# A change to a kernel

A Trainium2 kernel in Tile. Each change is traced through the code before it is run; then its result is given, and at the end why.

## The inputs

From the reference program:

~~~python
kernel_name = 'mk_gnn_preln_d1_gnn_r8_ca77dd'
_drawn_inputs = setup_inputs
def setup_inputs(seed: int=0):
    np.random.seed(seed)
    _w = jnp.asarray
    def _rec_inputs():
        import jax
        import jax.numpy as jnp
        _gk = jax.random.key(seed)
        x = -0.000202 + 1 * jax.random.normal(jax.random.fold_in(_gk, 1), (6250, 128), jnp.float32)
        src = jax.random.randint(jax.random.fold_in(_gk, 2), (200000,), 0, 6250, jnp.int32)
        dst = jnp.minimum((6250 * jax.random.uniform(jax.random.fold_in(_gk, 3), (200000,)) ** 2.0).astype(jnp.int32), 49999)
        _o = jnp.argsort(dst, stable=True)
        src = src[_o]
        dst = dst[_o]
        edge_attr_20 = jax.random.uniform(jax.random.fold_in(_gk, 11), (200000, 20), jnp.float32, 0.0, 1)
        edge_weight1 = jax.random.uniform(jax.random.fold_in(_gk, 13), (200000, 1), jnp.float32, 0.0, 1)
        return (x, src, dst, edge_attr_20, edge_weight1)
    x, src, dst, edge_attr_20, edge_weight1 = _rec_inputs()
    def _L0_gnn_setup():
        import jax, jax.numpy as jnp
        import numpy as np
        N_ATOMS = 6250
        N_PAIRS = 200000
        F = 128
        NF = 128
        RBF = 20
        LOG2 = float(np.log(2.0))
        def shifted_softplus(x):
            return jax.nn.softplus(x) - LOG2
        key = jax.random.key(seed)
        ks = jax.random.split(key, 12)
        inv = lambda n: 1.0 / np.sqrt(n)
        return {'atomic_embedding': jax.random.normal(ks[0], (N_ATOMS, F), jnp.float32), 'pair_indices': jax.random.randint(ks[1], (2, N_PAIRS), 0, N_ATOMS, jnp.int32), 'f_ij': jax.random.uniform(ks[2], (N_PAIRS, RBF), jnp.float32), 'f_ij_cutoff': jax.random.uniform(ks[3], (N_PAIRS, 1), jnp.float32), 'W_in': jax.random.normal(ks[4], (F, NF), jnp.float32) * inv(F), 'W_f1': jax.random.normal(ks[5], (RBF, NF), jnp.float32) * inv(RBF), 'b_f1': jnp.zeros((NF,), jnp.float32), 'W_f2': jax.random.normal(ks[6], (NF, NF), jnp.float32) * inv(NF), 'b_f2': jnp.zeros((NF,), jnp.float32), 'W_o1': jax.random.normal(ks[7], (NF, F), jnp.float32) * inv(NF), 'b_o1': jnp.zeros((F,), jnp.float32), 'W_o2': jax.random.normal(ks[8], (F, F), jnp.float32) * inv(F), 'b_o2': jnp.zeros((F,), jnp.float32)}
    _L0_gnn_all = _L0_gnn_setup()
    _L0_gnn_in = {k: v for k, v in _L0_gnn_all.items() if k in ('W_in', 'W_f1', 'b_f1', 'W_f2', 'b_f2', 'W_o1', 'b_o1', 'W_o2', 'b_o2')}
    del _L0_gnn_all
    return {'x': x, 'src': src, 'dst': dst, 'edge_attr_20': edge_attr_20, 'edge_weight1': edge_weight1, 'L0_gnn_W_in': _L0_gnn_in['W_in'], 'L0_gnn_W_f1': _L0_gnn_in['W_f1'], 'L0_gnn_b_f1': _L0_gnn_in['b_f1'], 'L0_gnn_W_f2': _L0_gnn_in['W_f2'], 'L0_gnn_b_f2': _L0_gnn_in['b_f2'], 'L0_gnn_W_o1': _L0_gnn_in['W_o1'], 'L0_gnn_b_o1': _L0_gnn_in['b_o1'], 'L0_gnn_W_o2': _L0_gnn_in['W_o2'], 'L0_gnn_b_o2': _L0_gnn_in['b_o2']}
def setup_inputs(seed=0):
    import zlib
    import numpy as np
    out = dict(_drawn_inputs(seed))
    spreads = {'L0_gnn_b_f1': (0.0, 0.1),
     'L0_gnn_b_f2': (0.0, 0.1),
     'L0_gnn_b_o1': (0.0, 0.1),
     'L0_gnn_b_o2': (0.0, 0.1)}
    factors = {}
    for name, (base, spread) in spreads.items():
        noise = np.random.default_rng([zlib.crc32(name.encode()), seed]).standard_normal(out[name].shape)
        drawn = base * np.exp(spread * noise) if base else spread * noise
        out[name] = jnp.asarray(drawn.astype(out[name].dtype))
    for name, factor in factors.items():
        out[name] = (out[name] * factor).astype(out[name].dtype)
    return out
~~~

## The kernel

This version passes the check below. Parts that the changes do not touch are left out, as marked.

~~~python
from contextlib import ExitStack
import concourse.bass as bass
import concourse.tile as tile
from concourse import mybir
from concourse._compat import with_exitstack
F32 = mybir.dt.float32
BF16 = mybir.dt.bfloat16
I32 = mybir.dt.int32
I16 = mybir.dt.int16
F16 = mybir.dt.float16
AF = mybir.ActivationFunctionType
ALU = mybir.AluOpType
AX = mybir.AxisListType
PSUM = bass.MemoryType.PSUM
DRAM = bass.MemoryType.DRAM
SP = mybir.EngineType.SP
EPS = 1e-5
P = 128
SC = 1024
SEG = 512
GRP = 16
CAP = 32
# ... lines 23 to 29 stand in the diff
RLAST = 2
RKQ = 8
ULAG = 7
AT = {
    "pm": (1, "D2"), "rem1": (2, "DM"), "rem2": (2, "DR"), "ext": (2, "AX"), "p0": (3, "PE2"), "p1": (3, "PE2"),
    "p2": (4, "PE1"), "p3": (4, "PE1"), "o0": (4, "A0"), "o1": (4, "A0"), "o2": (5, "L"), "o3": (5, "A0"), "rg0": (4, "A1"), "rg1": (5, "A1"),
    "over_pe": (1, "PE1"), "over_out": (1, "PE1"), "over_idx": (5, "DM"), "over_dg": (6, "L"), "over_row": (6, "PE2"),
    "over_eq": (1, "D0"), "over_sum": (8, "PE2"), "over_copy": (1, "A0"), "over_ji": (2, "DM"), "over_int": (3, "AX"),
    "so0": (-4, "D2"), "so1": (-2, "D2"), "so2": (-1, "DR"), "evac": (1, "DM"), "unit": (0, "PE2"), "rk_group": (-6, "DR"),
    "rk_local": (-2, "D2"), "rk_count": (-5, "PE2"), "rk_own": (-4, "D0"), "rk_over": (-2, "PE2"), "rk_slot": (-1, "D1"),
    "stat": (-1, "DR"), "rs0": (0, "AX"), "norm": (0, "D2"), "tp": (1, "PE2"), "relu": (2, "AE"), "mm": (2, "PE1"),
    "x1": (3, "L"), "rm": (3, "D0"), "x2": (3, "A2"), "x3": (4, "DR"), "fmax": (-4, "D2"), "f1": (0, "A1"),
    "f2": (0, "D2"), "f3": (1, "A2"), "f4": (1, "D2"), "l_eq": (1, "DM"), "l_count": (2, "PE2"), "l_dup": (1, "D0"),
    "l_scan": (1, "D1"), "l_before": (1, "PE2"), "l_index": (1, "D0"), "l_id": (2, "DR"), "l_place": (4, "PE2"),
    "l_take": (1, "D0"), "l_dg": (0, "AE"), "l_same": (1, "D0"), "l_sum": (1, "PE2"), "l_copy": (1, "L"),
    "l_ji": (1, "DM"), "l_int": (4, "L"),
}
UCLASS = 0
LSHIFT = 0
MAGIC = 12582912.0
BIG = 1024
SW = 16
LEARLY = 12
LLAG = 12
LASTLAG = 5
LCAP = 7
LZERO = (9, 11, 13, 41)
PW = 387
MW = 388
PREP_GAP = 9
TAIL_AHEAD = 5
WIN = 21
WSEG = 256
HB = 64
NR = 3 * WIN
NACC = 4
FPARTS = ((0, 3), (3, 2), (5, 1))
CQ = 16
EARLY_N = 256
ZMAX = 60.0
@with_exitstack
def tile_gnn(ctx: ExitStack, tc: tile.TileContext, x, fB, cT, srcT, srcr, srci, dstr, win_, wf1, wf2, bias, bo1c, wo1,
             wo2, consts, ident, cmap, out, n_edges):
    nc = tc.nc
    N = out.shape[0]
    NP = x.shape[0]
    NB, RB, BE = fB.shape
    EP = NB * BE
    KF = 6 * RB
    K1 = KF + 3
    FE = RB * BE // P
    NSC = EP // SC
    HALF = NSC // 2
    spread = big(NSC)
    NCH = -(-n_edges // P)
    NQ = -(-NCH // 4)
    NPT = NP // P
    groups = node_groups(NP)
    tgroups = [(g * 512, min(4, (NP - g * 512) // P)) for g in range(-(-NP // 512))]
    NG = len(groups)
    caps = base_caps(NP, NSC)
    ACC_R = NP + P
    GN = NP // GRP
    ZR = 10 if ACC_R % 10 == 0 else 1
    ZEARLY = 3
    K1_END, K2_END, K3_END = 0, 12, 100
    Z2, Z3 = [0, 1, 1, 2, 2, 3, 3, 3, 3, 3], range(14, 44, 3)
    mpq = sorted_quads(NQ)
    mpi = {q: n for n, q in enumerate(mpq)}
    rounds = unit_rounds(mpq)
    uslots = unit_slots(rounds)
    units = {i for us in uslots for i in us}
    mbufs = [max(len(qs) + sum(q > qs[-1] and q + 4 <= us[2 * j + 1] for q in mpq) for qs, us in zip(rounds, uslots))
             for j in range(2)]
    splain = [q for q in range(NQ) if q not in mpi]
    plain = {q: n for n, q in enumerate(splain)}
    NS = len(splain)
    SR = -(-NS // 2)
    LB, LE = listed(NS) if spread else (0, 0)
    CE = min(128, EP // P) if spread else EP // P
# ... lines 110 to 131 left out
    wk = edge.enter_context(tc.tile_pool(name="wk", bufs=2))
    sp_ = edge.enter_context(tc.tile_pool(name="sp", bufs=4))
    ps = edge.enter_context(tc.tile_pool(name="ps", bufs=2, space=PSUM))
# ... lines 135 to 163 left out
    iotw = cp.tile([P, GN // 2 + SLOTS], F16, name="iot")
    iot = iotw[:, GN // 2:]
# ... lines 166 to 244 left out
        hps = ps.tile([P, 4, P], F32, tag="B", name="hps", bufs=4)
# ... lines 246 to 255 left out
        xps = ps.tile([P, 4, P], F32, tag="B", name="xps", bufs=4)
# ... lines 257 to 384 left out
        t = ps.tile([P, 512], F32, tag="B", name="lcnt", bufs=4)
# ... lines 386 to 407 left out
        t = ps.tile([P, 512], F32, tag="B", name="lpre", bufs=4)
# ... lines 409 to 419 left out
        nc.vector.tensor_scalar(bad, row, float(P), None, op0=ALU.is_gt)
# ... lines 421 to 443 left out
        t = ps.tile([P, 512], F32, tag="B", name="lid", bufs=4)
# ... lines 445 to 457 left out
    def l_start(j):
        mp["L", j] = {"so": idl[:, j:j + 1]}
# ... lines 460 to 468 left out
        t = ps.tile([P, 512], F32, tag="B", name="lsum", bufs=4)
# ... lines 470 to 522 left out
            pp = ps.tile([P, 2, 256], F32, tag="B", name="pp", bufs=4)
# ... lines 524 to 573 left out
    def rank_group(r):
        qs = mpq[RKQ * r:RKQ * r + RKQ]
        nc4 = 4 * len(qs)
        srcf = wk.tile([P, 4 * RKQ], F32, tag="srcf", name="srcf", bufs=1)
        o = 4 * (NS + RKQ * r)
        nc.vector.tensor_scalar(srcf[:, :nc4], srcT_sb[:, o:o + nc4], float(GN // 2), None, op0=ALU.subtract)
        srcf = srcf[:, :nc4]
        cnt = wk.tile([P, 4 * RKQ], F32, tag="cnt", name="cnt", bufs=1)[:, :nc4]
        nc.vector.tensor_scalar(cnt, srcf, 1.0 / GN, 0.5 / GN, op0=ALU.mult, op1=ALU.add)
# ... lines 583 to 587 left out
        rk[r] = {"G": G[:, :nc4], "n": nc4, "qs": qs, "srcf": srcf, "cnt": cnt}
    def rank_local(r):
        nc4 = rk[r]["n"]
        ext = exts[r % 2]
        nc.vector.scalar_tensor_tensor(ext[:, :nc4, 1], rk[r]["cnt"], float(-GN), rk[r]["srcf"], op0=ALU.mult,
# ... lines 593 to 612 left out
        t = ps.tile([P, 512], F32, tag="B", name="rkp", bufs=4)
# ... lines 614 to 618 left out
        nc.vector.tensor_reduce(rank, rk[r]["ps"][:, :n * GRP].rearrange("p (x g) -> p x g", g=GRP), axis=AX.X,
                                op=ALU.max)
# ... lines 621 to 624 left out
        t = ps.tile([P, 512], F32, tag="B", name="rko", bufs=4)
# ... lines 626 to 657 left out
        pt = mp[q]["pt"]
        a = pt[:, :, (k - 1) * P:k * P]
        nc.vector.tensor_tensor(pt[:, :, k * P:(k + 1) * P], a, high(a), op=ALU.subtract)
        if k == 2:
            del st[q]
    def part_ext(q):
        r, j = divmod(mpi[q], RKQ)
        nc.scalar.copy(mp[q]["pt"][:, :, 3 * P:MW], rk[r]["ext"][:, 4 * j:4 * j + 4])
    def permute(q, k):
        h, s = divmod(k, 2)
        t = ps.tile([P, 512], F32, tag="B", name="pq", bufs=4)
        for c in (2 * h, 2 * h + 1):
            nc.tensor.matmul(t[:, :MW], mp[q]["pm"][:, c, s * P:(s + 1) * P], high(mp[q]["pt"][:, c:c + 1, :MW])[:, 0],
                             start=(c == 2 * h), stop=(c == 2 * h + 1))
        mp[q]["q", k] = t
    def perm_out(q, k):
        h, s = divmod(k, 2)
        if s == 0:
            mp[q]["sg", h] = wk.tile([P, 2, MW], BF16, tag="eq", name="sg", bufs=3)
        nc.scalar.copy(mp[q]["sg", h][:, s], mp[q].pop(("q", k))[:, :MW])
    def regroup(q, h):
        sg = mp[q].pop(("sg", h))
        for j in range(2):
            if h == 0:
                mp[q]["ms", j] = wk.tile([P, 2, MW], BF16, tag=f"ms{j}", name="mst", bufs=mbufs[j])
            nc.sync.dma_start(mp[q]["ms", j][h::2].rearrange("p s f -> p (s f)"),
                              sg[j * HB:(j + 1) * HB].rearrange("p s f -> p (s f)"))
    def over_pe(q):
        qs = mpq[mpi[q] // 2 * 2:mpi[q] + 1]
        t = ps.tile([P, 512], F32, tag="B", name="po", bufs=4)
        for p in qs:
            for c in range(4):
                nc.tensor.matmul(t[:, :PW], mp[p]["pm"][:, c, GRP * BCAP:], high(mp[p]["pt"][:, c:c + 1, :PW])[:, 0],
                                 start=(p == qs[0] and c == 0), stop=(p == q and c == 3))
        mp[q]["po"] = t
    def over_out(q):
        nc.scalar.copy(mos[mpi[q] // 2 % 2][:, :PW], mp[q].pop("po")[:, :PW])
    def over_idx(q):
        mo = mos[mpi[q] // 2 % 2]
        so = sp_.tile([P, 1], F32, tag="ovs", name="ovs", bufs=5)
        nc.vector.scalar_tensor_tensor(so, mo[:, PW - 1:PW], float(GN), mo[:, PW - 2:PW - 1], op0=ALU.mult, op1=ALU.add)
        mp[q]["so"] = so
    def over_dg(q):
        jd = sp_.tile([P, 2], F32, tag="ojd", name="ojd", bufs=5)
        nc.scalar.activation(jd[:, 0:1], mp[q]["so"], AF.Identity, bias=off)
        mp[q]["jd"] = jd
    def over_row(q):
        t = ps.tile([P, 512], F32, tag="B", name="orow", bufs=4)
        if q in mpi:
            mo = mos[mpi[q] // 2 % 2]
            for k in range(2):
                nc.tensor.matmul(t[:, :P], mo[:, PW - 2 + k:PW - 1 + k].to_broadcast([P, P]), unit2[:, k],
                                 start=(k == 0), stop=(k == 1))
        else:
            nc.tensor.matmul(t[:, :P], onesf, mp[q]["dg"], start=True, stop=True)
        mp[q]["row"] = t
    def over_eq(q):
        eq = wk.tile([P, P], BF16, tag="oeq", name="oeq", bufs=1)
        nc.vector.tensor_scalar(eq, mp[q].pop("row")[:, :P], mp[q]["so"], None, op0=ALU.is_equal)
        mp[q]["eq"] = eq
    def over_sum(q):
        t = ps.tile([P, 512], F32, tag="B", name="osum", bufs=4)
        mo = mos[mpi[q] // 2 % 2]
        nc.tensor.matmul(t[:, :P + 4], mp[q]["eq"], mo[:, 2 * P:], start=True, stop=False)
        nc.tensor.matmul(t[:, :P], mp[q]["eq"], mo[:, P:2 * P], start=False, stop=False)
        nc.tensor.matmul(t[:, :P], mp[q]["eq"], mo[:, :P], start=False, stop=True)
        mp[q]["sum"] = t
    def over_copy(q):
        s = sp_.tile([P, 132], F32, tag="os", name="os", bufs=6)
        nc.scalar.copy(s[:, :P + 4], mp[q].pop("sum")[:, :P + 4])
        mp[q]["os"] = s
    def over_ji(q):
        s, jd = mp[q]["os"], mp[q]["jd"]
        nc.vector.scalar_tensor_tensor(jd[:, 1:2], s[:, P + 3:P + 4], wgt2, jd[:, 0:1], op0=ALU.is_lt, op1=ALU.mult)
    def over_int(q):
        ji = sp_.tile([P, 1], I32, tag="oji", name="oji", bufs=5)
        nc.scalar.activation(ji, mp[q]["jd"][:, 1:2], AF.Identity, bias=trash)
        mp[q]["ji"] = ji
    def over_scatter(q):
        scatter(mp[q]["os"][:, :P], mp[q]["ji"][:, 0:1])
# ... lines 738 to 744 stand in the diff
    un = {}
    def unit_pe(r, s):
        ts = []
        for g in range(4):
            t = ps.tile([P, 512], F32, tag="B", name="un", bufs=4)
            ts.append(t)
        qs = rounds[r]
        for q in qs:
            for k in range(3):
                for g in range(4):
                    v = slice(g * CAP, (g + 1) * CAP)
                    nc.tensor.matmul(ts[g][:, :GN], mp[q]["ms", s // 2][v, s % 2, k * P:(k + 1) * P], mp[q]["oh"][v],
                                     start=(q == qs[0] and k == 0), stop=(q == qs[-1] and k == 2))
        un[r, s] = ts
    def unit_evac(r, s):
        for g, t in enumerate(un.pop((r, s))):
            o = (8 * (s % 2) + 4 * (s // 2) + g) * GN
            v = accT[:, o:o + GN]
            if r == 0:
                nc.vector.tensor_copy(v, t[:, :GN])
            else:
                nc.vector.tensor_tensor(v, t[:, :GN], v, op=ALU.add)
    def s3_scatter(q):
        if q in mpi:
            return
        if plainq(q):
            for c in range(nchunks(q)):
                scatter(st[q]["s"][:, c, :P], st[q]["ji"][:, c:c + 1])
        else:
            w, k = divmod(plain[q] - LB, SW)
            for c in range(nchunks(q)):
                scatter(st[q]["m"][:, c, :P], lst["ji", w][:, 4 * k + c:4 * k + c + 1], l_base(w) + P)
        del st[q]
    idx = {}
    late = {}
    def load_idx(s, lo, hi, tag, **kw):
        dst_sb = pg.tile([HALF, hi - lo], I32, tag=tag, name="dst_sb", **kw)
        nc.sync.dma_start(dst_sb, dstr[s * HALF:(s + 1) * HALF, lo:hi])
        idx[s, lo] = dst_sb
    def c_load(b):
        n = min(4 * CQ, EP // P - 4 * CQ * b)
        t_ = ld.tile([P, 4 * CQ], F32, tag="cb", name="cb", bufs=2)
        nc.sync.dma_start(t_[:, :n], cT[:, 4 * CQ * b:4 * CQ * b + n])
        late["c", b] = t_
    def src_cols(a, b):
        t_ = wk.tile([P, b - a], I32, tag="lm", name="srci", bufs=2)
        nc.sync.dma_start(t_, srcT[:, a:b])
        late["srci", a] = t_
    def src_narrow(a, b, eng):
        eng.tensor_copy(srcT_sb[:, a:b], late["srci", a])
    def src_rows(tag, cast_tag):
        src_i = pg.tile([SR, SC], I32, tag=tag, name="src_i")
        nc.sync.dma_start(src_i, srci[:SR, :])
        late["src_i"] = src_i, cast_tag
    def src_cast(eng):
        src_i, tag = late.pop("src_i")
        s16 = pg.tile([SR, SC], I16, tag=tag, name="s16")
        eng.tensor_copy(s16, src_i)
        nc.sync.dma_start(src16[:SR, :], s16)
    with tc.manual_schedule():
        nc.scalar.preload_act_table_set("natural_log_exp_and_others")
        nc.gpsimd.memset(zero, 0.0)
        nc.gpsimd.iota(iotw, pattern=[[1, GN // 2 + SLOTS]], base=-(GN // 2), channel_multiplier=0, allow_small_or_imprecise_dtypes=True)
        fts = []
        for i in range(2):
            ft_ = cp.tile([P, 2 * SC], BF16, name=f"ft{i}")
            fts.append(ft_)
            nc.gpsimd.memset(ft_[96:P, :], 1.0)
        for j in range(ZEARLY):
            zero_piece(nc.gpsimd, 0, j)
        xt_load(0)
        nc.scalar.dma_start(con, consts)
        fb_load(0)
        nc.scalar.dma_start(idt, ident)
        load_idx(0, 0, SC, "pm")
        src_rows("pm", "pt")
        nc.scalar.dma_start(win_sb, win_)
        nc.scalar.dma_start(w1f, wf1)
        for a, b in ((0, CE), (4 * NS, CB)) if CB > CE else ((0, CE),):
            src_cols(a, b)
# ... lines 825 to 898 left out
        def consts_late():
# ... lines 900 to 907 left out
            nc.vector.tensor_scalar(unit2[:, 1], iot[:, :P], lane, float(GN), op0=ALU.is_equal, op1=ALU.mult)
# ... lines 909 to 913 left out
            nc.vector.tensor_scalar(iotl, iotw[:, GN // 2:GN // 2 + P + LCAP], float(LCAP - 1), None, op0=ALU.subtract)
# ... lines 915 to 1001 left out
            bps = ps.tile([P, 4, P], F32, tag="B", name="bps", bufs=4)
# ... lines 1003 to 1011 left out
            late["wabs"] = t_, v_
        def bound_sum():
            t_ = ps.tile([P, 512], F32, tag="B", name="gps", bufs=4)
            nc.tensor.matmul(t_[:, :P], late["wabs"][1], late["wabs"][0], start=True, stop=True)
            late["gps"] = t_
        def bound_max():
            nc.vector.tensor_reduce(zcol[:, 0:1], late["gps"][:, :P], axis=AX.X, op=ALU.max)
        def large_own():
            nc.vector.tensor_reduce(zcol[:, 1:2], fmax, axis=AX.X, op=ALU.max)
            nc.vector.scalar_tensor_tensor(zcol[:, 1:2], zcol[:, 1:2], 1.0, zcol[:, 0:1], op0=ALU.max, op1=ALU.mult)
            nc.vector.tensor_scalar(zcol[:, 2:3], zcol[:, 1:2], ZMAX, None, op0=ALU.is_gt)
        def large_any():
            t_ = ps.tile([P, 512], F32, tag="B", name="lps", bufs=4)
            nc.tensor.matmul(t_[:, 0:1], onesf, zcol[:, 2:3], start=True, stop=True)
            late["lps"] = t_
        def large_all():
            nc.vector.tensor_scalar(zcol[:, 3:4], late["lps"][:, 0:1], 0.0, None, op0=ALU.is_gt)
        def r0_load(g):
            o, T = tgroups[g]
            t_ = ld.tile([P, 4, P], F32, tag="fb", name="r0t", bufs=2)
            nc.sync.dma_start(wide(t_[:, :T], T), rows(accs[0], o, T))
            pst["r", g] = t_
        def r0_tp(g):
            T = tgroups[g][1]
            tp = ps.tile([P, 4, P], F32, tag="B", name="rtp", bufs=4)
            for t in range(T):
                nc.tensor.transpose(tp[:, t, :], pst["r", g][:, t, :], idt)
            pst["p", g] = tp
        def r0_add(g):
            o, T = tgroups[g]
            v = nodes(accT, o, T)
            nc.vector.tensor_tensor(v, tiles(pst["p", g], T), v, op=ALU.add)
        def x_load(k):
            tag, n = (("pt", 3), ("pt", 3), ("pm", 2), ("pm", 2))[k]
            t_ = pg.tile([P, MW, 4] if tag == "pt" else [P, 4, 2 * P], F32, tag=tag, name="xl")
            v = t_.rearrange("p a b -> p (a b)")
            g0 = sum((3, 3, 2, 2)[:k])
            for g in range(g0, min(g0 + n, len(tgroups))):
                o, T = tgroups[g]
                xl[g] = v[:, (g - g0) * 512:(g - g0 + 1) * 512].rearrange("p (t f) -> p t f", f=P)
                nc.sync.dma_start(wide(xl[g][:, :T], T), rows(x, o, T))
        def x_last(g):
            o, T = tgroups[g]
            xl[g] = fts[(g - 10) // 2].bitcast(F32)[:, (g - 10) % 2 * 4 * P:((g - 10) % 2 + 1) * 4 * P].rearrange("p (t f) -> p t f", f=P)
            nc.sync.dma_start(wide(xl[g][:, :T], T), rows(x, o, T))
        def x_bias(g):
            T = tgroups[g][1]
            v = xl[g][:, :T]
            nc.vector.tensor_tensor(v, v, bo2b.unsqueeze(1).to_broadcast([P, T, P]), op=ALU.add)
        if spread:
            k = clear(mid + 9, busy, 2)
            at(k - 1, "D2", bound_abs)
            at(k, "PE2", bound_sum)
            at(k + 1, "D0", bound_max)
            k = clear(NQ - 1, busy, 2)
            at(k - 1, "D2", large_own)
            at(k, "PE2", large_any)
            at(k + 1, "D0", large_all)
        else:
            for fn in (bound_abs, bound_sum, bound_max):
                at(0, "D0", fn)
            for fn in (large_own, large_any, large_all):
                at(NQ + 1, "D0", fn)
        at(mid, "L", late_loads)
        at(mid + 6 if spread else 0, "PE2", late_bias)
        at(mid + 7 if spread else 0, "D0", late_add)
        xl = {}
        for k in range(4):
            at(mpq[-1] + 7 + k, "L", x_load, k)
        for g in range(10, len(tgroups)):
            at(max(NQ + 1, mpq[-1] + 11), "L", x_last, g)
        for g in range(len(tgroups)):
            at(mpq[-1] + (10 if g < 10 else 7) + g, "D2", x_bias, g)
        r0_at = 0
        for g in range(len(tgroups)):
            i = clear(max(r0_at + 1, ret_at + 5), units)
            r0_at = i
            at(i - 2, "L", r0_load, g)
            at(i, "PE2", r0_tp, g)
            at(i + 1, "D0", r0_add, g)
# ... lines 1092 to 1098 stand in the diff
            k = max(k + 1, i + AT["rk_own"][0])
            at(k, AT["rk_own"][1], rank_own, r)
            k = clear(max(k, i + AT["rk_over"][0]), units)
            at(k, AT["rk_over"][1], rank_over, r)
            k = max(k + 1, i + AT["rk_slot"][0])
            assert k <= i + 1
            at(k, AT["rk_slot"][1], rank_slot, r)
        for k in range(1, -(-NS // 2)):
            if not LB <= 2 * k < LE:
                at(max(0, splain[2 * k] - 4), "L", sb_load, k)
        for w in range(NW):
            for g in range(wsize[w] // 4):
                n = LB + SW * (w - 1) + 4 * g - LSHIFT
                i = splain[n] + 2 if w else 6 + 2 * g
                while w and (i not in mpi or i in units):
                    i -= 1
                for k in range(2):
                    kk = (LB + SW * w + 4 * g) // 2 + k
                    at(max(0, i + k - 2), "L", sb_load, kk)
                    put("l_eq", i + k, l_eq, kk)
                i = put("l_count", i, l_count, (LB + SW * w) // 4 + g, busy=units)
                k = put("l_dup", i, l_dup, w, g)
            i = put("l_scan", i, l_scan, w)
            i = put("l_before", i - 1, l_before, w, busy=units)
            put("l_index", i, l_index, w)
            assert i + 1 <= splain[LB + SW * w] + 1
            put("l_id", i, l_id, w)
            i = put("l_place", i, l_place, w, busy=units)
            put("l_take", i, l_take, w)
            i = clear(wend[w] + wlag[w], units)
            at(i, "L", l_start, w)
            put("l_dg", i, l_dg, w)
            at(i, "PE2", over_row, ("L", w))
            put("l_same", i, l_same, w)
            k = clear(i + AT["l_sum"][0], units)
            at(k - 1, "L", l_load, w)
            at(k, AT["l_sum"][1], l_sum, w)
            put("l_copy", k, l_copy, w)
            put("l_ji", k, l_ji, w)
            k = put("l_int", k, over_int, ("L", w))
            at(k, "S", over_scatter, ("L", w))
        if LE:
            for k in range(NACC):
                at(LZERO[k], "L", zero_list, k)
        for q in mpq:
            put("pm", q, perm_oh, q)
            put("rem1", q, part_rem, q, 1)
            put("rem2", q, part_rem, q, 2)
            put("ext", q, part_ext, q)
            if q + 4 in units:
                for s in range(4):
                    at(q + 3, "PE2", permute, q, s)
                for s in range(4):
                    at(q + 3, "PE2", perm_out, q, s)
                for h in range(2):
                    at(q + 4, "L", regroup, q, h)
            else:
                for s in range(4):
                    put(f"p{s}", q, permute, q, s)
                    put(f"o{s}", q, perm_out, q, s)
                for h in range(2):
                    put(f"rg{h}", q, regroup, q, h)
            if mpi[q] % 2 or q == mpq[-1]:
                k = mpq[mpi[q] + 1] if mpi[q] + 1 < len(mpq) else q + 3
                put("over_pe", k, over_pe, q)
                put("over_out", k, over_out, q)
                put("over_idx", q, over_idx, q)
                put("over_dg", q, over_dg, q)
                k = put("over_row", q, over_row, q, busy=units)
                put("over_eq", k, over_eq, q)
                k = put("over_sum", q, over_sum, q, busy=units)
                put("over_copy", k, over_copy, q)
                put("over_ji", k, over_ji, q)
                k = put("over_int", k, over_int, q)
                at(k, "S", over_scatter, q)
        last = mpq[-1]
        for r, us in enumerate(uslots):
            for s, k in enumerate(us):
                for h in range(3):
                    d, point = AT[f"so{h}"]
# ... lines 1179 to 1206 left out
        for i in range(max(NQ + 7, last + 22, r0_end + 2, lend + 24)):
# ... lines 1208 to 1342 left out
            pp = ps.tile([P, 132], F32, tag="B", name="fpp", bufs=4)
# ... lines 1344 to 1385 left out
            w = tgroups[g][1] * P
            z = pt.tile([P, 512], F32, tag="z", name="tz", bufs=4)
            nc.tensor.matmul(z[:, :w], wo1_sb, tl[g]["oT"][:, :w], start=True, stop=True)
            tl[g]["z"] = z
        def t_ln(g):
            w = tgroups[g][1] * P
            z = tl[g]["z"]
            e = tk.tile([P, 512], F32, tag="e", name="te")
            nc.scalar.activation(e[:, :w], z[:, :w], AF.Abs, bias=bo1_sb)
            nc.scalar.activation(e[:, :w], e[:, :w], AF.Exp, scale=-1.0)
            l = tk.tile([P, 512], F32, tag="l", name="tl")
            nc.scalar.activation(l[:, :w], e[:, :w], AF.Ln, bias=half, scale=0.5)
            tl[g]["l"] = l
        def t_act(g):
            w = tgroups[g][1] * P
            a = tk.tile([P, 512], F32, tag="a", name="ta")
            nc.vector.scalar_tensor_tensor(a[:, :w], tl[g]["z"][:, :w], nbo1, tl[g]["l"][:, :w], op0=ALU.max,
                                           op1=ALU.add)
            tl[g]["act"] = a
        def t_y(g):
            y = pt.tile([P, 4, P], F32, tag="y", name="ty")
            for t in range(tgroups[g][1]):
                nc.tensor.matmul(y[:, t, :], tl[g]["act"][:, t * P:(t + 1) * P], wo2_sb, start=True, stop=True)
            tl[g]["y"] = y
        def t_out(g):
            o, T = tgroups[g]
            w = T * P
            y = tk.tile([P, 4, P], F32, tag="yo", name="yo")
            nc.vector.tensor_tensor(y[:, :T], tl[g]["y"][:, :T], xl[g][:, :T], op=ALU.add)
            if N - o >= w:
                nc.sync.dma_start(rows(out, o, T), wide(y[:, :T], T))
            else:
                n = min(T, 2)
                for h in range(T // n):
                    b = o + h * n * P
                    full, rest = divmod(min(max(N - b, 0), n * P), n)
                    if full:
                        nc.sync.dma_start(out[b:b + full * n, :].rearrange("(p t) f -> p t f", t=n),
                                          y[:full, h * n:(h + 1) * n])
                    if rest:
                        nc.sync.dma_start(out[b + full * n:b + full * n + rest, :].rearrange("(p t) f -> p t f", p=1),
                                          y[full:full + 1, h * n:h * n + rest])
            del tl[g]
        for g in range(min(TAIL_AHEAD, TG)):
            for k in (1, 2, 3):
                t_load(g, k)
        for j in range(-1, TG + 4):
            if TAIL_AHEAD <= j + TAIL_AHEAD < TG:
                for k in (1, 2, 3):
                    t_load(j + TAIL_AHEAD, k)
            if j + 1 < TG:
                t_sum1(j + 1)
                t_sum2(j + 1)
            if 0 <= j < TG:
                t_tp(j)
            if 0 <= j - 1 < TG:
                t_cp(j - 1)
                t_z(j - 1)
            if 0 <= j - 3 < TG:
                t_act(j - 3)
                t_y(j - 3)
            if 0 <= j - 1 < TG:
                t_ln(j - 1)
            if 0 <= j - 4 < TG:
                t_out(j - 4)
def sorted_quads(nq):
    qs, q = [], MP0
    while q < nq - MPEND:
        qs.append(q)
        q += MPGAPS[(len(qs) - 1) % len(MPGAPS)]
    return qs
def unit_rounds(qs):
    n = max(1, (len(qs) + RND - 1 - RLAST) // RND)
    return [qs[RND * r:RND * (r + 1)] for r in range(n - 1)] + [qs[RND * (n - 1):]]
UCLASSES = (lambda i, g: i in g and i - 3 not in g, lambda i, g: i in g, lambda i, g: i not in g,
            lambda i, g: True, lambda i, g: i not in g and i - 3 not in g)
def unit_slots(rounds):
    end = rounds[-1][-1]
    grouped = {q for qs in rounds for q in qs}
    out, used = [], set()
# ... lines 1466 to 1472 stand in the diff
            while i in used or (not last and i <= end and not UCLASSES[UCLASS](i, grouped)):
                i += 1
            used.add(i)
            us.append(i)
        out.append(us)
    return out
def listed(ns):
    return LEARLY, ns // 4 * 4
def unit_its(qs):
    return {i for us in unit_slots(unit_rounds(qs)) for i in us}
def clear(i, busy, n=1):
    while any(i + k in busy for k in range(n)):
        i += 1
    return i
def node_groups(n):
    first = min(EARLY_N, n)
    return [(0, first // P)] + [(o, min(2, (n - o) // P)) for o in range(first, n, 256)]
def big(n_sc):
    return n_sc >= 64
def prep_start(g):
    busy = unit_its(sorted_quads(4 * PREP_GAP * (g + 8)))
    return clear(7 + PREP_GAP * (g - 1), busy, 2) - 1
def base_caps(n, n_sc):
    groups = node_groups(n)
    caps = []
    for s in range(n_sc):
        ready = n
        if big(n_sc) or s < 2:
            for g in range(1, len(groups)):
                if prep_start(g) + 3 >= 2 * s - 4:
                    ready = groups[g][0]
                    break
        caps.append(ready - WIN)
    return caps
def _layout(inputs):
    import numpy as np
    p = "L0_gnn_"
    x = np.asarray(inputs["x"])
    src, dst = np.asarray(inputs["src"]), np.asarray(inputs["dst"])
    f, c = np.asarray(inputs["edge_attr_20"]), np.asarray(inputs["edge_weight1"])
    n, e = x.shape[0], src.shape[0]
    rb = f.shape[1]
    be = 4 * SC
    np_ = -(-n // P) * P
    ep = -(-e // be) * be
    pad = ep - e
    xp = np.pad(x, ((0, np_ - n), (0, 0)))
    fp = np.pad(f, ((0, pad), (0, 0)))
    srcp = np.concatenate([src, (np.arange(pad) * (n // P) % n).astype(src.dtype)])
    dstp = np.pad(dst, (0, pad), mode="edge")
    n_sc = ep // SC
    caps = np.array(base_caps(np_, n_sc), np.float32)
    lane = np.arange(P)
    con = np.zeros((P, 16), np.float32)
    con[:, 0] = lane % HB // 3
    con[:, 1] = np.power(3.0, 63.0 - lane)
    con[:, 2] = 2.0 * con[:, 1]
    con[:, 3] = np_ + lane
    con[:, 4] = 0.5
    con[:, 13] = lane
    con[:, 14] = np_ // GRP // 2 - con[:, 3]
    con[:6 * rb, 15] = 1.0 / 6
    con[6 * rb:6 * rb + 3, 15] = 1.0 / 3
    nch = -(-e // P)
    nq = -(-nch // 4)
    mq = sorted_quads(nq)
    order = [q for q in range(nq) if q not in mq] + mq + list(range(nq, ep // P // 4))
    cols = np.array([4 * q + c for q in order for c in range(4)])
    cmap = np.empty(ep // P, np.int32)
    cmap[cols] = np.arange(ep // P)
    con[:n_sc // 2, 5] = caps[:n_sc // 2]
    con[:n_sc // 2, 6] = caps[n_sc // 2:]
    part = np.array([0, 0, 0, 1, 1, 2])
    for r in range(6 * rb + 3):
        con[r, 7 + (part[r // rb] if r < 6 * rb else r - 6 * rb)] = 1.0
    for r in range(3):
        con[r, 10 + r] = con[HB + r, 10 + r] = 1.0
    idt = np.eye(P).astype(np.float32)
    wf1, bf1 = np.asarray(inputs[p + "W_f1"]), np.asarray(inputs[p + "b_f1"])
    return {
# ... lines 1553 to 1586 left out
~~~

## The check

Each version is built for the chip and then run in the instruction-level simulator with its race detector on. The run must end, and the outputs must be finite and agree with the reference within bounds. A version can fail by a data race, a semaphore race, a deadlock, NaN or inf, wrong values, a read of memory that it has not written, or a refusal by the build. The simulator fills memory that was never written with NaN and refuses most reads of bytes that still belong to an earlier tile. Tile gives a tile its slot at its first write; tiles of one tag take their slots in the order in which the code first writes them, while other ready work may be reordered; a deadlock over slots is found when the kernel is built.

## Change 1, to the kernel above

~~~diff
--- before.py
+++ after.py
@@ -23,7 +23,7 @@
 BCAP = 16
 OVC = 128
 SLOTS = GRP * BCAP + OVC
-MP0 = 4
+MP0 = 2
 MPGAPS = (2,)
 MPEND = 1
 RND = 8
@@ -738,7 +738,7 @@
     def unit_oh(r, s, h):
         qs = rounds[r]
         for q in qs[h * len(qs) // 3:(h + 1) * len(qs) // 3]:
-            so = wk.tile([P, GN], BF16, tag="so", name="so", bufs=RND + 1)
+            so = wk.tile([P, GN], BF16, tag="so", name="so", bufs=RND + RLAST)
             w = mp[q]["ms", s // 2][:, s % 2].bitcast(F32)
             nc.vector.tensor_scalar(so, iotw[:, :GN], w[:, 3 * P // 2:3 * P // 2 + 1], None, op0=ALU.is_equal)
             mp[q]["oh"] = so
@@ -1092,7 +1092,7 @@
         for r in range(-(-len(mpq) // RKQ)):
             i = mpq[RKQ * r]
             early = i < 8
-            i = max(i, 6)
+            i = max(i, 4)
             put("rk_group", i, rank_group, r)
             put("rk_local", i, rank_local, r)
             k = put("rk_count", i, rank_count, r, busy=units)
@@ -1466,7 +1466,7 @@
     for r, qs in enumerate(rounds):
         a = qs[-1] + ULAG
         last = r == len(rounds) - 1
-        step = 2 if last else (rounds[r + 1][-1] - qs[-1]) / 4
+        step = 2 if last else min(RND // 2, (rounds[r + 1][-1] - qs[-1]) / 4)
         us = []
         for s in range(4):
             i = a + int(s * step)
~~~

### Trace

1. Hunks in order.
 - `MP0` 4→2: first sorted quad, so `mpq`, `splain`, `NS`, rounds, unit slots and the column order of `cmap` change.
 - Tag "so": bufs 9→10 (`RND + RLAST`), [128, 392] bf16.
 - Rank start: `max(i, 6)`→`max(i, 4)`. It moves the placement of the `rk_*` stages for r = 0.
 - `unit_slots`: step of non-last rounds capped at 4. It touches the unit iterations and `mbufs` for tags ms0/ms1.

2. Sizes. 200000 edges give EP = 200704, NSC = 196, NCH = 1563, NQ = 391; NP = 6272, GN = 392. `mpq` was 4..388 (193 quads) and is now 2..388 (194). `splain` is 0,1,3,..,389,390, so NS = 197 (was 198). `listed` gives `ns // 4 * 4` = 196 both times, and SR = 99 both times. `splain[2*98]` = `splain[196]` = 390 is in range. `_layout` calls the same `sorted_quads(nq)`, so host order and kernel order agree, and `o = 4 * (NS + RKQ * r)` starts at column 788 as `order` places it.

3. Rounds and "so". (194+5)//8 = 24 rounds: 23 of 8 and a last of 10 (was 9). Could the last round overrun the tag? `unit_oh` takes 3+3+4 = 10 one-hots, which must all live until `unit_pe` reads them. Nine slots would have been one short; `bufs=RND + RLAST` gives ten. The last round used 9 of 9 before and uses 10 of 10 now. Growth is 800 bytes per partition (784 padded to a multiple of 32); the total cannot be formed because pools are left out.

4. Unit slots. Round 0 ends at 16: a = 23, raw 23,27,31,35, moved by `UCLASSES[0]` to 24,28,32,36. A middle round ending at L gets L+8, +12, +16, +20; the next starts at L+24, so there is no collision. Round 22 ends at 368; the uncapped step would be 20/4 = 5, capped to 4: 376,380,384,388. The last round: 395,397,399,401, as before.

5. ms buffers. j = 0: q+4 ≤ L+12 admits 4 later quads, 12. j = 1: q+4 ≤ L+20 admits 8, 16. Round 22: `us[3]` = 388 admits 370..384, 8 again. The old values are also 12 and 16. Quad 386 regroups at 390, after unit 388 has read its tiles. No slot is missing, and neither tag grows.

6. Phase against PSUM tag "B". `unit_pe` takes all four slots. Units were 2 mod 4 with odd-index sorted quads 2 mod 4; now both are 0 mod 4, so the relative phases of `permute`, `over_pe`, `over_row` and `over_sum` are the same. `if q + 4 in units` still moves the permutes to q+3. The last pair (386, 388) is now complete; `over_pe` uses k = 391 and lands at 392, `over_row` at 394, `over_sum` at 396, none of them a unit slot. `mos` for index 193 is mos[0]; its previous user, q = 380, has its sum at 388, moved to 389, before `over_out` at 392.

7. Last regroup: q = 388 lands at 392 and 393; `unit_oh` h = 2 for slot 395 nominally stands at 394 and takes the last four quads, after the write. The lines that place h are partly left out.

8. Rank of group 0. q = 2 needs its slots for `perm_oh` at 3, "D2". With i = 4, `rk_slot` is nominally at 3, "D1"; with 6 it would be 5, too late. So 4 is needed. But `rk_group` becomes 4-6 = -2 and `rk_count` -1, where they were 0 and 1. Are negative iterations run? `for i in range(max(...` starts at 0, while `put` and any prologue are left out. If they were dropped, `rk[0]` would be missing at build. If both were clamped to 0, the order of "DR" and "PE2" within an iteration would decide. `fmax` also carries offset -4, which suggests early stages are handled but does not prove it. This stays open.

9. List windows. `splain[n]` = 2n-1 for n ≥ 2, two later than before. Window 0 keeps i = 6+2g and its assert against `splain[12]` = 23 loosens from 21. Window 1: 25→24 is a unit, 23 is not sorted, 22 is taken. No printed assert tightens here.

10. End. `clear(NQ - 1, busy, 2)` may now give 390, as slot 390 became 388; `large_own` then stands at 389. The `fmax` stage placement is left out, but NQ-1 is the code's own lower bound.

11. Weighing. The count changes agree: ten one-hots, 12 and 16 ms tiles, 197 plain quads. The riskiest new access is the rank of quad 2 with `rk_group` at -2, whose closing line is not printed; the fitting `rk_slot` at 3 is the printed evidence in its favour. No printed line shows a fault, so a pass is forecast, with a build failure as the main alternative.

Verdict before the run: it passes the check (chance of passing: 66 in 100).

### Result

The version passed the check. It also gave the right result on a Trainium2 chip.

## Why change 1 passed

A near version deadlocked:

~~~text
DeadlockException: Deadlock detected!
Tile un_39723 (needed by I-39727, InstMatmult from kernel.py::756) is waiting for a slot of tag 'B' of pool 'ps' (bufs=4); all of that tag's slots are held by orow_39692, orow_39694, un_39721, un_39722.
Tile so_39690 (needed by I-39691, InstTensorScalarPtr from kernel.py::743) is waiting for a slot of tag 'so' (without tag= or offset=, a tile's tag is its name) of pool 'wk' (bufs=9); all of that tag's slots are held by so_39599, so_39601, so_39603, so_39671, so_39673, so_39675, so_39684, so_39686, so_39688.
If the tiles on a line above must be live at the same time, raise bufs= for their tag or give some of them another tag.
[cut]
~~~

From that version to this one:

~~~diff
--- before.py
+++ after.py
@@ -739,5 +739,5 @@
         qs = rounds[r]
         for q in qs[h * len(qs) // 3:(h + 1) * len(qs) // 3]:
-            so = wk.tile([P, GN], BF16, tag="so", name="so", bufs=RND + 1)
+            so = wk.tile([P, GN], BF16, tag="so", name="so", bufs=RND + RLAST)
             w = mp[q]["ms", s // 2][:, s % 2].bitcast(F32)
             nc.vector.tensor_scalar(so, iotw[:, :GN], w[:, 3 * P // 2:3 * P // 2 + 1], None, op0=ALU.is_equal)
~~~

The easiest place to break was the last unit round. `MP0 = 2` makes 194 sorted quads, so `unit_rounds` gives 23 rounds of eight and a last one of ten. `unit_oh` writes 3, 3 and 4 one-hots for a slot. The first product, at the first quad, starts `ts[g]`, and the last quad's product stops it, so all ten must be available before the accumulation can end.

`bufs=RND + RLAST` supplies ten slots. The near version had `bufs=RND + 1`, nine. Its message lists nine held "so" tiles, in groups of three, three and three, with `so_39690`, the tenth, waiting at the `tensor_scalar` of `unit_oh`.

At the same time the matmul of `unit_pe` waits for `un_39723` in tag "B", whose four slots are held by two `orow` and two `un` tiles. Likely the `orow` tiles could not be released because the Vector-engine comparisons that read them (`over_eq` for a sorted pair) stood behind the blocked one-hot in that engine's order; the message is cut and does not name that link.

The deciding count comes from the code and the message: all ten one-hots are written ahead of the round's `unit_pe`, and with nine slots the tenth must wait for a matmul of `unit_pe` to free one, while that matmul waits for a slot of tag "B". With the tenth slot the same kernel was built, passed and gave the right result on the chip.

The trace in hindsight. The forecast was right, by the real cause. Step 3 decided it: ten one-hots in the last round against ten slots, "one short" with nine, exactly as the near version's message shows. Recounted: 194 quads, 197 plain quads, `ms` tiles 12 and 16, slots 376, 380, 384, 388, then 395 to 401. One detail of step 9 is false: `splain[2]` moves from 2 to 3, one later and not two, and the formula 2n-1 does not hold for the last entry, `splain[196]` = 390; neither affects the windows. Step 6 counted phases of tag "B" but did not link them to the one-hots; the message shows both tags in one deadlock. Steps 7, 8 and 10 rested partly on left-out lines. The result settles step 8's doubt in this build: starting group 0 with `rk_group` at -2 neither lost the stage nor broke its order. It also settles that the placement in step 10 holds.

To carry over. When a change to a schedule's start or spacing alters how many items fall into the last, larger group, recount that group's size and compare it with the `bufs` of every tag whose tiles are all written before the work that reads and frees them.
